# A change to a kernel

A Trainium2 kernel in raw Bass. Each change is traced through the code before it is run; then its result is given, and at the end why.

## The inputs

The reference program's inputs, by name, type and shape:

~~~text
L0_attn_X: float32 [1, 1024, 256]
L0_attn_Wq: float32 [256, 256]
L0_attn_Wk: float32 [256, 64]
L0_attn_Wv: float32 [256, 64]
L0_attn_Wo: float32 [256, 256]
L0_ffn_gate_weight: float32 [16, 256]
L0_ffn_expert_bias: float32 [16]
L0_ffn_gate_proj: float32 [16, 128, 256]
L0_ffn_up_proj: float32 [16, 128, 256]
L0_ffn_down_proj: float32 [16, 256, 128]
L0_ffn_shared_gate: float32 [128, 256]
L0_ffn_shared_up: float32 [128, 256]
L0_ffn_shared_down: float32 [256, 128]
L0_c: float32 [1, 256]
L0_wmod: float32 [256, 1536]
L1_attn_Wq: bfloat16 [4, 256, 256]
L1_attn_bq: bfloat16 [4, 256]
L1_attn_Wk: bfloat16 [4, 256, 256]
L1_attn_bk: bfloat16 [4, 256]
L1_attn_Wv: bfloat16 [4, 256, 256]
L1_attn_bv: bfloat16 [4, 256]
L1_attn_Wo: bfloat16 [4, 256, 256]
L1_attn_bo: bfloat16 [4, 256]
L1_ffn_gate_w: float32 [64, 256]
L1_ffn_gate_bias: float32 [64]
L1_ffn_w1: float32 [64, 64, 256]
L1_ffn_w2: float32 [64, 256, 64]
L1_ffn_shared_up: float32 [256, 256]
L1_ffn_shared_down: float32 [256, 256]
L1_c: float32 [1, 256]
L1_wmod: float32 [256, 1536]
~~~

## The kernel

This version passes the check below. Parts that the changes do not touch are left out, as marked.

~~~python
import concourse.bass as bass
from concourse import mybir
from concourse.alu_op_type import AluOpType as ALU
from contextlib import ExitStack
import itertools
import numpy as np
F32 = mybir.dt.float32
F32R = mybir.dt.float32r
BF16 = mybir.dt.bfloat16
I32 = mybir.dt.int32
ACT = mybir.ActivationFunctionType
AX = mybir.AxisListType
P = 128
T = 1024
D = 256
NJ = T // P
NC = D // P
HALF = 512
NH = T // HALF
BANKS = 8
EPS = 1e-5
HEADS, KV_HEADS, DH = 32, 8, 8
GQ = HEADS // KV_HEADS
# ... lines 24 to 28 left out
E0, G0, TOPG0, K0, SCALE0 = 16, 4, 2, 4, 2.5
E1, G1, TOPG1, K1, SCALE1 = 64, 8, 4, 6, 2.5
LAYERS = 4
class Order:
    def __init__(self, eng, sem):
        self.eng, self.sem, self.done, self.peak = eng, sem, 0, 0
    def mark(self, ins):
        ins.then_inc(self.sem, 1)
        self.done = self.done + 1
        return ins
    def settle(self):
        self.eng.wait_ge(self.sem, self.done)
    def link(self, ins):
        self.mark(ins)
        self.settle()
class Chip:
    def __init__(self, nc, ctx):
        self.nc, self.ctx = nc, ctx
        self.ps = ctx.enter_context(nc.psum_tensor("ps", [P, BANKS, HALF], F32))
        self.xT = self.sb("xT", [P, NC, T])
        self.h_hi = self.sb("h_hi", [P, NC, T], F32R)
        self.h_lo = self.sb("h_lo", [P, NC, T], F32R)
        self.ident = self.sb("ident", [P, P])
        self.mods = [self.sb(f"mod{i}", [P, 12]) for i in range(2)]
        self.part_sems = [self.sem("ln_" + s) for s in
                          ("tok", "rstd", "xna", "xnd", "back", "hi", "hf", "lo", "ord")]
        self.parts, self.turned_parts, self.marks = 0, 0, 0
        self.warm, self.warmed = self.sb("warm", [P, 16]), 0
    def sb(self, name, shape, dt=F32, ctx=None):
        return (ctx or self.ctx).enter_context(self.nc.sbuf_tensor(name, shape, dt))
    def sem(self, name):
        return self.ctx.enter_context(self.nc.semaphore(name))
    def keep_busy(self, bank, n, width=HALF):
        for _ in range(n):
            self.nc.tensor.matmul(self.ps[:, bank, 0:width], self.ident[:], self.xT[:, 0, 0:width], start=True, stop=True)
    def warm_up(self, function):
        self.nc.scalar.activation(self.warm[:, self.warmed:self.warmed + 1], self.ident[:, 0:1], function)
        self.warmed += 1
def mod_col(chip, layer, which, c):
# ... lines 68 to 75 stand in the diff
        self.c_act = chip.sb(n + "ca", [P, NC], ctx=ctx)
        self.tmp = chip.sb(n + "t", [P, 3, 2, NC], ctx=ctx)
        self.raw = chip.sb(n + "raw", [P, 6 * NC], ctx=ctx)
        self.w_in, self.c_done, self.act_done, self.mm_done, self.kept, self.ready, self.order_sem = (
# ... lines 80 to 86 stand in the diff
        act.wait_ge(self.c_done, 16)
# ... lines 88 to 110 stand in the diff
        order.link(nc.vector.tensor_scalar(minus, gates, -1.0, None, ALU.mult))
        order.mark(nc.vector.tensor_scalar(sign, sign, 2.0, -1.0, ALU.mult, ALU.add))
# ... lines 113 to 119 stand in the diff
        self.xn = chip.sb(n + "xn", [P, 4, D], ctx=ctx) if xn is None else xn
        self.hf = chip.sb(n + "hf", [P, NC, HALF], ctx=ctx) if hf is None else hf
        self.shared = hf is not None
        self.st = chip.sb(n + "st", [P, 4, 6], ctx=ctx)
        if pair is None:
            self.all_mv = chip.sb(n + "mv", [P, 4, 2], ctx=ctx)[:]
            self.all_small = [chip.sb(n + s, [P, 4], ctx=ctx)[:] for s in ("var", "r0", "r1", "rs", "nm")]
            own = slice(0, 4)
        else:
            self.all_mv, self.all_small = pair.mv[:], [a[:] for a in pair.small]
            own = slice(name * 4, name * 4 + 4)
        self.mv, self.small = self.all_mv[:, own, :], [a[:, own] for a in self.all_small]
class PairTiles:
    def __init__(self, chip, ctx):
        self.mv = chip.sb("lnp_mv", [P, 8, 2], ctx=ctx)
        self.small = [chip.sb("lnp_" + s, [P, 8], ctx=ctx) for s in ("var", "r0", "r1", "rs", "nm")]
class NormPart:
    STATS, INVERT = 9, 2 + 3 * RSQRT_STEPS
    def __init__(self, nc, chip, tiles, layer, shift, scale, half, token_banks, back_banks, inverts=1, loaded=None):
        self.nc, self.chip, self.layer, self.shift, self.scale, self.half = nc, chip, layer, shift, scale, half
        self.token_banks, self.back_banks = token_banks, back_banks
        self.xn, self.hf, self.st, self.mv = tiles.xn, tiles.hf, tiles.st, tiles.mv
        self.shared = tiles.shared
        self.var, _, _, self.rstd, self.nmr = tiles.small
        self.all_mv, self.all_small, self.inverts = tiles.all_mv, tiles.all_small, inverts
        self.base = chip.marks
        chip.marks += self.STATS + (self.INVERT if inverts else 0)
        self.k = chip.parts
        chip.parts += 1
        self.loaded, self.turned = loaded, chip.turned_parts
        chip.turned_parts += loaded is None
        (self.tok_ready, self.rstd_ready, self.xn_act, self.xn_dve, self.back_ready,
         self.hi_ready, self.hf_ready, self.lo_ready, self.order_sem) = chip.part_sems
    def order(self, dve):
        order = Order(dve, self.order_sem)
        order.done = self.base
# ... lines 156 to 160 left out
    def columns(self):
        return slice(self.half * HALF, (self.half + 1) * HALF)
# ... lines 163 to 179 left out
        nc, order = self.nc, self.order(dve)
# ... lines 181 to 190 left out
        nc, order = self.nc, self.order(dve)
# ... lines 192 to 196 left out
        for step in range(RSQRT_STEPS):
# ... lines 198 to 216 left out
    def finish_act(self, act):
        chip, nc = self.chip, self.nc
# ... lines 219 to 221 left out
        nc.scalar.activation(self.hf[:, 0, :], chip.ps[:, self.back_banks[0], :], ACT.Identity,
                             bias=mod_col(chip, self.layer, self.shift, 0),
                             scale=mod_col(chip, self.layer, self.scale, 0)).then_inc(self.hi_ready, 1)
        act.wait_ge(self.hi_ready, 3 * self.k + 1)
        for c in range(NC):
            if c:
                act.wait_ge(self.hf_ready, self.k + 1)
            nc.scalar.activation(chip.h_hi[:, c, self.columns()], self.hf[:, c, :], ACT.Copy).then_inc(self.hi_ready, 1)
    def finish_scale(self, dve):
        chip, nc = self.chip, self.nc
# ... lines 232 to 234 left out
        nc.vector.tensor_scalar(self.hf[:, 1, :], chip.ps[:, self.back_banks[1], :],
                                mod_col(chip, self.layer, self.scale, 1), mod_col(chip, self.layer, self.shift, 1),
                                ALU.mult, ALU.add).then_inc(self.hf_ready, 1)
    def finish_low(self, dve):
        chip, nc = self.chip, self.nc
        for c in range(NC):
            if c:
                dve.wait_ge(self.hf_ready, self.k + 1)
            dve.wait_ge(self.hi_ready, 3 * self.k + 2 + c)
# ... lines 244 to 253 stand in the diff
        block = ctx.enter_context(nc.Block())
        xv = x.rearrange("a (j p) d -> p (a j) d", p=P)
        @block.sync
        def _(sp):
            sp.dma_start(chip.ident[:], ident).then_inc(id_in, 16)
# ... lines 259 to 266 stand in the diff
            att.split(pool, mod.ready)
        @block.tensor
        def _(pe):
            pe.wait_ge(id_in, 16)
            for half in range(NH):
                pe.wait_ge(x_in[half], 16)
                for c in range(NC):
                    for q in range(4):
                        last = nc.tensor.transpose(chip.ps[:, half * NC + c, q * P:(q + 1) * P],
# ... lines 276 to 287 stand in the diff
            for half in range(NH):
# ... lines 289 to 297 stand in the diff
                part.finish_low(dve)
        @block.scalar
        def _(act):
            for half in range(NH):
                for c in range(NC):
                    act.wait_ge(turned, half * NC + c + 1)
                    nc.scalar.activation(chip.xT[:, c, half * HALF:(half + 1) * HALF], chip.ps[:, half * NC + c, :],
                                         ACT.Copy).then_inc(kept, 1)
            mod.activate(act)
            for part in parts:
                part.scale_act(act)
            act.wait_ge(mod.ready, 1)
            for part in parts:
                part.finish_act(act)
def three_parts(pe_out, nc, w_hi, w_lo, m_hi, m_lo, chunks, opens=True, closes=True):
    n = 3 * len(chunks)
    i = 0
    for k in chunks:
        for w, m in ((w_hi, m_hi), (w_hi, m_lo), (w_lo, m_hi)):
            last = nc.tensor.matmul(pe_out, w(k), m(k), start=(opens and i == 0), stop=(closes and i == n - 1))
            i += 1
    return last
class Attention0Weights:
    loaded = True
    def __init__(self, nc, chip, ctx, wq, wk, wv, output, rep_q, rep_k, lanes):
        self.nc = nc
        self.sources = (wq, 0, D), (wk, D, D + 64), (wv, D + 64, D + 128)
        self.constants = rep_q, rep_k, lanes
        self.raw = chip.sb("ap_w", [P, NC, D + 2 * 64], ctx=ctx)
        self.wd = [chip.sb(f"ap_wd{i}", [P, NC, 5, 2, 64], F32R, ctx) for i in range(2)]
        self.wv = [chip.sb(f"ap_wv{i}", [P, NC, 64], F32R, ctx) for i in range(2)]
        self.rk = output.out[:, 0:4, :].rearrange("p j (g n) -> p (j g) n", n=P)
        self.rk_r = chip.sb("ap_rk_r", [P, KV_HEADS, P], F32R, ctx)
        self.rq = chip.sb("ap_rq", [P, 2, P], ctx=ctx)
        self.lane = chip.sb("ap_lane", [P, 2], ctx=ctx)
        self.w_in, self.c_in, self.w_split, self.r_ready, self.v_zeroed, self.order_sem = (
            chip.sem("ap_" + s) for s in ("w", "c", "split", "r", "vz", "sord"))
    def load(self, sp):
        rep_q, rep_k, lanes = self.constants
        for w, a, b in self.sources:
            sp.dma_start(self.raw[:, :, a:b], w.rearrange("(k p) n -> p k n", p=P)).then_inc(self.w_in, 16)
        sp.dma_start(self.rk, rep_k).then_inc(self.c_in, 16)
        sp.dma_start(self.rq[:], rep_q).then_inc(self.c_in, 16)
        sp.dma_start(self.lane[:], lanes).then_inc(self.c_in, 16)
    def split(self, pool, repq_r, id_r, ident, columns_ready):
        nc, order = self.nc, Order(pool, self.order_sem)
        pool.wait_ge(self.w_in, 48)
# ... lines 345 to 357 left out
        pool.wait_ge(self.c_in, 48)
# ... lines 359 to 363 left out
class Attention0:
    loaded = True
    KREPS = 4
    def __init__(self, nc, chip, ctx, wq, wk, wv, output, rep_q, rep_k, lanes):
        self.nc, self.chip, self.output = nc, chip, output
        self.qT = chip.sb("a_qT", [P, 5, T], F32R, ctx)
        self.krep = chip.sb("a_krep", [P, self.KREPS, T], F32R, ctx)
        self.vall = chip.sb("a_vall", [P, KV_HEADS, NJ, QUAD], ctx=ctx)
        self.repq_r = chip.sb("a_repq_r", [P, 2, P], F32R, ctx)
        self.id_r = chip.sb("a_id_r", [P, P], F32R, ctx)
        self.kk = [chip.sb(f"a_kk{i}", [P, GQ, T], F32R, ctx) for i in range(2)]
        self.zeroed, self.kk_done = (chip.sem("a_" + s) for s in ("zeroed", "kk_done"))
        self.weights = Attention0Weights(nc, chip, ctx, wq, wk, wv, output, rep_q, rep_k, lanes)
    def clear_some(self, dve):
        self.nc.vector.memset(self.kk[0][:].bitcast(mybir.dt.uint32), 0).then_inc(self.zeroed, 1)
    def clear_rest(self, pool):
        self.nc.gpsimd.memset(self.vall[:], 0.0).then_inc(self.weights.v_zeroed, 1)
        self.nc.gpsimd.memset(self.kk[1][:].bitcast(mybir.dt.uint32), 0).then_inc(self.zeroed, 1)
        pool.wait_ge(self.weights.v_zeroed, 1)
# ... lines 383 to 392 stand in the diff
    KREPS = att.KREPS
    REP_STEP = 1
    SLOTS, LAG = 4, 2
    SCALE = float(DH) ** -0.5
    BLOCKS, BLOCKS_Q = GQ * NJ, GQ * NH
    SCORE_BANKS, MAX_BANKS, MAX_SIZE, PVB = (0, 2), (4, 6), (2, 1), 7
    QA_STEP, QB_STEP, TURN_STEP = 3, 6, 4
    TURN_LAST, OUT_TURN, OUT_PRODUCTS = 3, 4, 6
    ao = att.output
    with ExitStack() as ctx:
        qT, krep, vall, repq_r, id_r, out, kk = att.qT, att.krep, att.vall, att.repq_r, att.id_r, att.output.out, att.kk
        weights = att.weights
# ... lines 405 to 414 left out
        (score_full, score_free, max_full, max_free, m_ready, pv_mm, o_out, zeroed, job_done, order_sem) = (
            chip.sem("ac_" + s) for s in ("sful", "sfre", "mful", "mfre", "mrdy", "pv", "out", "zero", "job", "ord"))
# ... lines 417 to 463 left out
        def m_until(blocks):
            taken = []
            done = m_until.blocks
# ... lines 467 to 490 left out
        def _(pe):
# ... lines 492 to 503 left out
            def job(k):
                t, half = JOBS[k]
                cols = slice(half * HALF, (half + 1) * HALF)
# ... lines 507 to 510 left out
            def values_weights():
                bank = s_bank(("v", 0))
                for half in range(NH):
                    cols = slice(half * HALF, (half + 1) * HALF)
# ... lines 515 to 526 left out
            def keys(g):
                bank = s_bank(("rep", g))
                if g == 0:
                    pe.wait_ge(weights.r_ready, 1)
# ... lines 531 to 551 left out
            def max_blocks(x):
                bank = m_bank(x)
                for i in range(m_place[x][1]):
# ... lines 555 to 560 left out
                    if qh == 0 and j == 0 and half == 0:
                        pe.wait_ge(att.kk_done, g * GQ + 2 * pair + tile + 1)
# ... lines 563 to 572 left out
                                            kk[group_of(u)[0] % 2][rows, head_of(pair, tile), kt * P:(kt + 1) * P],
                                            qb[rows, u % 2, :], start=True, stop=True)
                last.then_inc(score_full, 1)
            def values(step):
# ... lines 577 to 582 stand in the diff
                for h in range(GQ):
                    last = nc.tensor.matmul(ps[h * QUAD:(h + 1) * QUAD, PVB, :], vall[:, group_of(u)[0], kt, :],
                                            probs[:, step % SLOTS, h, :], start=(kt == 0), stop=(kt == STEPS - 1),
                                            skip_group_check=True)
# ... lines 587 to 594 left out
            pe.wait_ge(weights.w_split, 1)
# ... lines 596 to 647 left out
        def _(act):
# ... lines 649 to 652 left out
            def values_out(u):
# ... lines 654 to 656 left out
                nc.scalar.activation(ot[:, u % 2, :], ps[:, PVB, :], ACT.Copy).then_inc(o_out, 1)
# ... lines 658 to 663 left out
            def keep_keys(g):
                n, slot, _, _ = s_place["rep", g]
                act.wait_ge(score_full, n + 1)
                if g >= KREPS:
                    act.wait_ge(att.kk_done, (g - KREPS + 1) * GQ)
# ... lines 669 to 699 left out
            for u in range(UNITS):
                for kt in range(STEPS):
                    step = u * STEPS + kt
# ... lines 703 to 708 left out
                    if step >= SLOTS:
                        act.wait_ge(pv_mm, step - SLOTS + 1)
# ... lines 711 to 720 left out
        def _(dve):
            order = Order(dve, order_sem)
            def join(k):
                t, half = JOBS[k]
                dve.wait_ge(score_free, s_place["job", k][0] + 1)
                nc.vector.scalar_tensor_tensor(qT[:, t, half * HALF:(half + 1) * HALF],
                                               hi[:, k % 2, :].bitcast(F32), lane[:, 0:1],
                                               ps[:, SCORE_BANKS[s_place["job", k][1]], :],
                                               ALU.mult, ALU.add).then_inc(job_done, 1)
# ... lines 730 to 752 left out
            def outputs(u):
# ... lines 754 to 757 left out
                order.link(nc.vector.reciprocal(rinv[:, u % 2], turned[:, :, :, DH]))
                cols = out[:, qh * 4:(qh + 1) * 4, g * (GQ * DH):(g + 1) * (GQ * DH)]
                nc.vector.tensor_tensor(cols.rearrange("p q (h d) -> p q h d", h=GQ), turned[:, :, :, 0:DH],
                                        rinv[:, u % 2].unsqueeze(3).to_broadcast([P, 4, GQ, DH]), ALU.mult)\
# ... lines 762 to 767 stand in the diff
                find_max(x)
                if i in AT_JOB:
                    join(AT_JOB[i])
            for u in range(UNITS):
# ... lines 772 to 782 left out
        def _(pool):
            pool.wait_ge(att.zeroed, 3)
            for g in range(KV_HEADS):
# ... lines 786 to 789 left out
                for h in (0, 2, 1, 3):
                    rows = slice(h * QUAD, (h + 1) * QUAD)
                    nc.gpsimd.tensor_copy(kk[g % 2][rows, h, :], krep[rows, g % KREPS, :]).then_inc(att.kk_done, 1)
                if g == 1:
                    pool.wait_ge(att.kk_done, 2 * GQ)
                    ao.split(pool, nc.gpsimd)
                    pool.wait_ge(ao.w_split, 1)
class Attention0Output:
    def __init__(self, nc, chip, ctx, wo):
        self.nc, self.chip, self.wo = nc, chip, wo
        self.out = chip.sb("a_out", [P, NJ, D], ctx=ctx)
        self.w_hi, self.w_lo = (chip.sb("ao_w" + s, [P, NC, D], F32R, ctx)[:] for s in "hl")
        self.hf = chip.sb("ao_hf", [P, NC, HALF], ctx=ctx)
        self.w_raw = self.hf[:, 0, :].rearrange("p (k n) -> p k n", k=NC)
        self.w_in, self.w_split, self.turned, self.hi_done, self.lo_done, self.mm, self.added, self.order_sem = (
            chip.sem("ao_" + s) for s in ("wi", "ws", "turned", "hi", "lo", "mm", "add", "ord"))
    def load(self, sp):
        sp.dma_start(self.w_raw, self.wo.rearrange("(k p) n -> p k n", p=P)).then_inc(self.w_in, 16)
    def split(self, eng, ops):
        order = Order(eng, self.order_sem)
        eng.wait_ge(self.w_in, 16)
        order.link(ops.tensor_copy(self.w_hi, self.w_raw))
        ops.tensor_tensor(self.w_lo, self.w_raw, self.w_hi.bitcast(F32), ALU.subtract).then_inc(self.w_split, 1)
    def columns(self, half):
        return slice(half * HALF, (half + 1) * HALF)
# ... lines 815 to 820 left out
    def keep_hi(self, eng, copy, half, banks):
        for c in range(NC):
            eng.wait_ge(self.turned, half * NC + c + 1)
            copy(self.chip.h_hi[:, c, self.columns(half)], self.chip.ps[:, banks[c], :]).then_inc(self.hi_done, 1)
# ... lines 825 to 830 left out
    def product(self, pe, half, c, banks):
        cols = self.columns(half)
        pe.wait_ge(self.w_split, 1)
        pe.wait_ge(self.lo_done, (half + 1) * NC)
        three_parts(self.chip.ps[:, banks[c], :], self.nc,
                    lambda k: self.w_hi[:, k, c * P:(c + 1) * P], lambda k: self.w_lo[:, k, c * P:(c + 1) * P],
                    lambda k: self.chip.h_hi[:, k, cols], lambda k: self.chip.h_lo[:, k, cols],
                    range(NC)).then_inc(self.mm, 1)
    def residual(self, dve, half, banks):
        for c in range(NC):
            cols = self.columns(half)
            dve.wait_ge(self.mm, half * NC + c + 1)
            self.nc.vector.scalar_tensor_tensor(self.chip.xT[:, c, cols], self.chip.ps[:, banks[c], :],
                                                mod_col(self.chip, 0, 2, c), self.chip.xT[:, c, cols],
                                                ALU.mult, ALU.add).then_inc(self.added, 1)
    def done(self, eng, half):
        eng.wait_ge(self.added, (half + 1) * NC)
def attention0_output(nc, chip, ao, parts, beside, exp, T_BANKS, M_BANKS):
    with nc.Block() as block:
# ... lines 850 to 856 left out
        def _(pool):
            pool.wait_ge(parts[0].rstd_ready, parts[0].k + 1)
# ... lines 859 to 872 left out
        def _(dve):
# ... lines 874 to 876 left out
            parts[0].finish_scale(dve)
            parts[1].stats(dve)
            parts[0].finish_low(dve)
        @block.scalar
        def _(act):
            ao.keep_hi(act, lambda dst, src: nc.scalar.activation(dst, src, ACT.Copy), 1, T_BANKS)
            parts[0].scale_act(act)
            parts[0].scale_rest(act)
            parts[0].finish_act(act)
# ... lines 886 to 894 stand in the diff
        self.raw, self.hi, self.lo = sb("w", [P, NC, E]), sb("wh", [P, NC, E], F32R), sb("wl", [P, NC, E], F32R)
        self.bias, self.tri = sb("b", [P, E]), sb("tri", [P, G, G])
        (self.w_in, self.b_in, self.w_split, self.split_order, self.logit_mm, self.sig_done, self.score_turned,
         self.bias_added, self.kept, self.cw_ready, self.turned, self.ready, self.order_sem) = (
            chip.sem(n + s) for s in ("w", "b", "ws", "so", "lg", "sg", "st", "ba", "kp", "cwr", "tu", "rdy", "ord"))
        self.name = n
    def extend(self, ctx):
        chip, E, G = self.chip, self.E, self.G
        ES, JG = E // G, NJ * G
        sb = lambda name, shape, dt=F32: chip.sb(self.name + name, shape, dt, ctx)
# ... lines 905 to 913 left out
    def load(self, sp):
        gate_w, gate_b, tri = self.sources
        E, G = self.E, self.G
        sp.dma_start(self.raw[:], gate_w.rearrange("(k p) n -> p k n", p=P)).then_inc(self.w_in, 16)
        sp.dma_start(self.bias[:], gate_b.rearrange("(a e) -> a e", a=1).to_broadcast([P, E])).then_inc(self.b_in, 16)
        sp.dma_start(self.tri[:], tri[:, 0:G, 0:G]).then_inc(self.b_in, 16)
    def split(self, pool):
        order = Order(pool, self.split_order)
        pool.wait_ge(self.w_in, 16)
        order.link(self.nc.gpsimd.tensor_copy(self.hi[:], self.raw[:]))
        self.nc.gpsimd.tensor_tensor(self.lo[:], self.raw[:], self.hi[:].bitcast(F32), ALU.subtract)\
            .then_inc(self.w_split, 1)
    def logits(self, pe, half):
# ... lines 927 to 933 stand in the diff
    def turn_scores(self, pe):
        for j in range(NJ):
            if j % 4 == 0:
                pe.wait_ge(self.sig_done, j // 4 + 1)
            last = self.nc.tensor.transpose(self.chip.ps[:, self.BANK, j * self.E:(j + 1) * self.E],
                                            self.scoreT[:, j * P:(j + 1) * P], self.chip.ident[0:self.E, 0:self.E])
        last.then_inc(self.score_turned, 1)
    def turn(self, pe):
        pe.wait_ge(self.cw_ready, 1)
        for j in range(NJ):
            last = self.nc.tensor.transpose(self.chip.ps[0:self.E, self.BANK + j // 4, (j % 4) * P:(j % 4 + 1) * P],
                                            self.cw[:, j, :], self.chip.ident[:])
            if j % 4 == 3:
                last.then_inc(self.turned, 1)
# ... lines 948 to 954 stand in the diff
        self.nc.scalar.activation(self.score[:],
                                  self.chip.ps[:, self.BANK, 0:NJ * self.E].rearrange("p (j e) -> p j e", j=NJ), ACT.Copy)\
            .then_inc(self.kept, 1)
    def choose(self, dve, between):
        nc, E, G, top, top_groups, top_k, scaling = (self.nc, self.E, self.G, self.top, self.top_groups,
                                                     self.top_k, self.scaling)
        ES, JG = E // G, NJ * G
        score, biased, bias, tri_t, gsum, gmask, gfill, cmp_a, cmp_b, masked, replaced, best, wsum, winv, cw = (
            self.score, self.biased, self.bias, self.tri, self.gsum, self.gmask, self.gfill, self.cmp_a, self.cmp_b,
            self.masked, self.replaced, self.best, self.wsum, self.winv, self.cw)
        order = Order(dve, self.order_sem)
# ... lines 966 to 969 left out
        tt(biased[:], turned, bias[:].unsqueeze(1).to_broadcast([P, NJ, E]), ALU.add).then_inc(self.bias_added, 1)
# ... lines 971 to 1022 left out
        dve.wait_ge(self.kept, 1)
# ... lines 1024 to 1029 left out
        tt(cw[:], masked[:], winv[:].unsqueeze(2).to_broadcast([P, NJ, E]), ALU.mult).then_inc(self.cw_ready, 1)
    def keep(self, dve):
        for half in range(NH):
            dve.wait_ge(self.turned, half + 1)
            self.nc.vector.tensor_copy(self.cwT[:, half * HALF:(half + 1) * HALF],
                                       self.chip.ps[0:self.E, self.BANK + half, :]).then_inc(self.ready, 1)
class Experts:
    loaded = False
    RAWS, CWS = 2, 4
    def __init__(self, nc, chip, ctx, tag, source, gated, n_plain, n_experts, slots, lag, looped, early, turn_after,
                 tail_ups, tail_downs, hold=None):
        self.nc, self.chip, self.source, self.gated = nc, chip, source, gated
        self.n_plain, self.n_experts, self.n_units = n_plain, n_experts, source.shape[0]
        self.slots, self.lag, self.early, self.turn_after = slots, lag, early, turn_after
        self.tail_ups, self.tail_downs = tail_ups, tail_downs
        self.ahead = n_plain + lag
        self.loop_end = self.n_units - tail_ups
        self.static = self.loop_end - looped * slots
        self.loops = looped
        self.ups = 2 if gated else 1
        self.wup = self.ups * NC * P
        self.wall = self.wup + D
        self.name = n = f"e{tag}_"
        self.raw = [chip.sb(f"{n}raw{i}", [P, self.wall], ctx=ctx) for i in range(self.RAWS)]
        self.w_hi, self.w_lo = [], []
        if hold is not None:
            places = [a[:].rearrange("p m c (s n) -> p (m c s) n", n=self.wall) for a in hold]
            self.w_hi, self.w_lo = ([place[:, i, :] for i in range(slots)] for place in places)
        self.add_slots(early, ctx)
        self.zero = chip.sb(n + "zero", [P, 1], ctx=ctx)
        self.w_in = [chip.sem(f"{n}win{i}") for i in range(self.RAWS)]
        self.w_split, self.down_mm, self.order_sem = (chip.sem(n + s) for s in ("ws", "dm", "po"))
# ... lines 1062 to 1085 left out
    def load_unit(self, sp, e, i, pos):
# ... lines 1087 to 1089 left out
        sp.dma_start(self.raw[slot][:], self.source[e]).then_inc(self.w_in[slot], 16)
    def split_unit(self, pool, order, e, i, pos):
# ... lines 1092 to 1095 left out
        order.done = e + 1
# ... lines 1097 to 1100 left out
        pool.wait_ge(self.w_in[raw_slot], round_ * 16 + 16)
        order.link(nc.gpsimd.tensor_tensor(w_hi[:], raw[:], self.zero[:].to_broadcast(list(raw.shape)), ALU.add))
        nc.gpsimd.tensor_tensor(w_lo[:], raw[:], w_hi[:].bitcast(F32), ALU.subtract).then_inc(self.w_split, 1)
    def load(self, sp):
        for e in range(self.RAWS):
            self.load_unit(sp, e, 0, e)
    def load_rest(self, sp):
        for e in range(self.RAWS, self.early + self.RAWS):
            self.load_unit(sp, e, 0, e)
    def split(self, pool):
        order = Order(pool, self.order_sem)
        order.link(self.nc.gpsimd.memset(self.zero[:], 0.0))
        for e in range(self.early):
            self.split_unit(pool, order, e, 0, e)
def experts(nc, chip, tag, exp, layer, router, begun, next_parts, beside=(), mod=None, out=None, a=None):
    NP, LAG, S, PRE, STATIC, CWS = exp.n_plain, exp.lag, exp.slots, exp.ahead, exp.static, exp.CWS
# ... lines 1117 to 1123 stand in the diff
        router.extend(ctx)
        if a is None:
            a = chip.sb(n + "a", [P, 2, HALF], ctx=ctx)
        t = chip.sb(n + "t", [P, S, 2, HALF], ctx=ctx)
        cwb = chip.sb(n + "cwb", [P, CWS, 2, HALF], ctx=ctx)
        hf = chip.sb(n + "hf", [P, RINGS, HALF], ctx=ctx)
        hh = chip.sb(n + "hh", [P, RINGS, HALF], F32R, ctx)
        hl = chip.sb(n + "hl", [P, RINGS, HALF], F32R, ctx)
        cw_dram = nc.dram_tensor(n + "cwd", (E, T), F32).ap()
        first_mm, up_mm, a_done, t_done, hf_done, hh_done, hl_done, cw_out, added = (
            chip.sem(n + s) for s in ("fm", "um", "a", "t", "hf", "hh", "hl", "cwo", "add"))
        cw_in = [chip.sem(f"{n}cwi{i}") for i in range(CWS)]
        if out is not None:
            turned, kept, kept_dve, stored = (chip.sem("s_" + s) for s in ("turned", "kept", "kd", "stored"))
# ... lines 1138 to 1164 left out
        def _(sp):
            for e in range(exp.early + exp.RAWS, PRE + 1):
                exp.load_unit(sp, e, 0, e)
            for half in range(NH):
                cols = slice(half * HALF, (half + 1) * HALF)
                sp.wait_ge(router.ready, half + 1)
                sp.dma_start(cw_dram[:, cols], router.cwT[:, cols]).then_inc(cw_out, 16)
# ... lines 1172 to 1186 left out
            if out is not None:
                for half in range(NH):
                    for i in range(2):
                        if (half, i) == (1, 0):
                            sp.wait_ge(kept_dve, 1)
                        else:
                            sp.wait_ge(kept, half * (NH - 1) + i + 1)
# ... lines 1194 to 1196 left out
        def low_part(eng, op, v, ring, source, hl_free):
            eng.wait_ge(hh_done, v + 1)
            if hl_free:
                eng.wait_ge(down_mm, v - (RINGS - 1))
            op(hl[:, ring, :], source, hh[:, ring, :].bitcast(F32), ALU.subtract).then_inc(hl_done, 1)
        @block.gpsimd
        def _(pool):
            order = Order(pool, exp.order_sem)
            if not gated:
                pool.wait_ge(router.cw_ready, 1)
# ... lines 1207 to 1210 left out
            pool.wait_ge(router.cw_ready, 1)
# ... lines 1212 to 1219 left out
        def _(pe):
            def up_of(e, slot, half, u, parity, waits):
                cols = slice(half * HALF, (half + 1) * HALF)
# ... lines 1223 to 1235 left out
            def down_of(slot, half, v, ring, first=False, last=False):
# ... lines 1237 to 1244 left out
                for c in range(NC):
                    mm = product(c, w_hi, hl, False, last)
                mm.then_inc(down_mm, 1)
# ... lines 1248 to 1250 left out
            def down(d, half):
                v = exp.down_index(d, half)
                down_of(d % S, half, v, v % RINGS, d == 0, d == n_units - 1)
            def body(e, i, pos):
                for half in range(2):
                    up_of(e, pos % S, half, e * 2 + half, half, True)
                    down_of((pos - LAG) % S, half, (e - LAG) * 2 + half, (2 * (pos - LAG) + half) % RINGS)
            for e in range(NP):
                up(e, 0)
# ... lines 1260 to 1274 stand in the diff
                begun.turn_back(pe)
                chip.keep_busy(0, 5, D)
                begun.done(pe)
                router.logits(pe, 1)
                up(0, 1)
                router.turn_scores(pe)
# ... lines 1281 to 1324 left out
        def _(act):
# ... lines 1326 to 1340 left out
            def high_part(v, ring, source, wait_on, count, hh_free):
                act.wait_ge(wait_on, count)
                if hh_free:
                    act.wait_ge(down_mm, v - (RINGS - 1))
                nc.scalar.activation(hh[:, ring, :], source, ACT.Copy).then_inc(hh_done, 1)
# ... lines 1346 to 1422 left out
        def _(dve):
# ... lines 1424 to 1458 left out
            def residual(half):
                d, cols = exp.down_index(n_units - 1, half), slice(half * HALF, (half + 1) * HALF)
# ... lines 1461 to 1535 left out
class Attention1Weights:
    loaded = False
    SCALE = float(D) ** -0.5
    def __init__(self, nc, chip, ctx, matrices, biases):
        self.nc, self.matrices, self.biases = nc, matrices, biases
        self.raw = chip.sb("b_wraw", [P, 4, NC, D], BF16, ctx)
        self.b_raw = chip.sb("b_braw", [P, 4, LAYERS, NC], BF16, ctx)
        self.w = chip.sb("b_w", [P, 2, NC, D], F32R, ctx)
        self.w_in, self.vo_in, self.b_in, self.w_ready = (chip.sem("b_" + s) for s in ("win", "voin", "bin", "wok"))
# ... lines 1545 to 1552 left out
    def load(self, sp):
        self.load_qk(sp, 0)
        for n, m in enumerate(self.biases):
            sp.dma_start(self.b_raw[:, n], m.rearrange("l p c -> p l c")).then_inc(self.b_in, 16)
        self.load_vo(sp, 0)
# ... lines 1558 to 1561 left out
def attention1(nc, chip, weights, before, after, router, exp, qk):
    ps = chip.ps
# ... lines 1564 to 1566 left out
    T_BANK, O_BANK = 4, 6
# ... lines 1568 to 1570 left out
    with ExitStack() as ctx:
# ... lines 1572 to 1587 left out
        w_in, vo_in, b_in, w_ready = weights.w_in, weights.vo_in, weights.b_in, weights.w_ready
# ... lines 1589 to 1619 left out
        def _(pe):
# ... lines 1621 to 1651 left out
            def layer(i, last_layer):
# ... lines 1653 to 1676 left out
                def values(half, c, first=0, last=NJ):
# ... lines 1678 to 1686 left out
                    mm = three_parts(ps[:, O_BANK + c, :], nc,
# ... lines 1688 to 1742 left out
        def _(act):
# ... lines 1744 to 1760 left out
            def layer(i, last_layer):
# ... lines 1762 to 1819 left out
        def _(dve):
            order = Order(dve, osem)
            MARKS = NJ
            def low(dst, psum, bias, hi, sem):
                nc.vector.scalar_tensor_tensor(dst, psum, bias, hi.bitcast(F32), ALU.add, ALU.subtract)\
                    .then_inc(sem, 1)
# ... lines 1826 to 1836 left out
            def low_fold(i, bank):
# ... lines 1838 to 1840 left out
                nc.vector.tensor_tensor(b_all[:, 3, i, :], ps[:, bank + 1, 0:NC], b_all[:, 3, i, :], ALU.add)                    .then_inc(vo_lo_done, 1)
# ... lines 1842 to 1850 left out
            def layer(i, last_layer):
# ... lines 1852 to 1866 left out
                def low_turned(j):
                    dve.wait_ge(t_hi, i * NJ + (j + 1))
                    cols = slice(j * P, (j + 1) * P)
                    nc.vector.tensor_tensor(pt_lo[:, :, cols],
                                            ps[:, T_BANK:T_BANK + 2, :].rearrange("p b (k q) -> p (b k) q", q=P),
                                            pt_hi[:, :, cols].bitcast(F32), ALU.subtract).then_inc(t_lo, 1)
# ... lines 1873 to 1876 left out
                def residual(half, c):
                    dve.wait_ge(o_mm, LAST * OB + (half * NC + c + 1))
                    nc.vector.scalar_tensor_tensor(chip.xT[:, c, halfcols(half)], ps[:, O_BANK + c, :],
                                                   mod_col(chip, 1, 2, c), chip.xT[:, c, halfcols(half)],
                                                   ALU.mult, ALU.add).then_inc(o_lo, 1)
# ... lines 1882 to 1944 left out
def two_adaln_layers_kernel(nc: bass.Bass, x, c0, wmod0, wq0, wk0, wv0, wo0, router0, router_bias0, experts0,
                            c1, wmod1, wq1, bq1, wk1, bk1, wv1, bv1, wo1, bo1, router1, router_bias1, experts1,
                            ident, rep_q, rep_k, lanes, tri, out):
    with ExitStack() as ctx:
        chip = Chip(nc, ctx)
        with ExitStack() as stage:
            output = Attention0Output(nc, chip, stage, wo0)
            tiles = [NormTiles(chip, stage, half + 2, output.out[:, half * 4:(half + 1) * 4, :], output.hf)
                     for half in range(NH)]
# ... lines 1954 to 1972 stand in the diff
                begun = parts[1]
                parts = [NormPart(nc, chip, tiles[0], 1, 0, 1, 0, (6, 7), (0, 2)),
                         NormPart(nc, chip, tiles[1], 1, 0, 1, 1, (4, 5), (6, 7))]
                experts(nc, chip, "0", exp, 0, router, begun, parts, (weights,), mod)
            qk = [chip.sb("b_qk" + s, [P, 2, NC, T], F32R, stage) for s in "hl"]
            router = Router(nc, chip, stage, "1", router1, router_bias1, tri, E1, G1, TOPG1, K1, SCALE1)
            exp = Experts(nc, chip, stage, "1", experts1, False, experts1.shape[0] - E1 // 2, E1, 8, 5, 3, 8, 5, 0, 4, qk)
            begun = parts[1]
            parts = [NormPart(nc, chip, tiles[0], 1, 3, 4, 0, (4, 5), (0, 2)),
# ... lines 1982 to 1985 left out
def shape_constants():
# ... lines 1987 to 2001 left out
    tri = np.broadcast_to(np.tril(np.ones((8, 8), np.float32), -1), (P, 8, 8)).copy()
# ... lines 2003 to 2009 left out
def squared_weights(w1, w2, s_up, s_down):
# ... lines 2011 to 2013 left out
    down = np.concatenate([s_down.T.reshape(-1, i, D), w2.transpose(0, 2, 1)]).reshape(-1, P, D)
    return np.ascontiguousarray(np.concatenate([up, down], axis=2))
def kernel(**inputs):
# ... lines 2017 to 2019 left out
    cols = lambda v: v.reshape(NC, P).T
# ... lines 2021 to 2042 left out
~~~

## The check

Each version is built for the chip and then run in the instruction-level simulator with its race detector on. The run must end, and the outputs must be finite and agree with the reference within bounds. A version can fail by a data race, a semaphore race, a deadlock, NaN or inf, wrong values, a read of memory that it has not written, or a refusal by the build. The simulator fills memory that was never written with NaN and refuses most reads of bytes that still belong to an earlier tile. The race detector takes semaphore waits and drains, with what follows from them, as order. Queue order serves between TensorE's matmuls and transposes, except in the row-tile case below; on another engine it does not order a compute instruction's write after an earlier compute instruction's read, whatever the distance. It also counts as data races, when nothing orders them, two engines on one PSUM bank and 32-partition quadrant, reads included; two matmuls from different row tiles of one tiling mode into one bank and quadrant; and two Pool instructions in which different Q7 cores both read or both write the same 16 partitions, the cores being counted from each operand's start partition. A wait on an engine's compute instruction covers its earlier compute instructions. Most reads of SBUF or PSUM bytes last written under another tensor's name are refused, padding included.

## Change 1, to the kernel above

~~~diff
--- before.py
+++ after.py
@@ -68,8 +68,9 @@
     return chip.mods[layer][:, which * NC + c:which * NC + c + 1]
 class Modulation:
     loaded = False
-    def __init__(self, nc, chip, ctx, layer, c_cols, wmod):
+    def __init__(self, nc, chip, ctx, layer, c_cols, wmod, cut=0):
         n = f"mo{layer}_"
+        self.cut = cut
         self.nc, self.chip, self.mod, self.c_cols, self.wmod = nc, chip, chip.mods[layer], c_cols, wmod
         self.w = chip.sb(n + "w", [P, NC, 6 * D], ctx=ctx)
         self.c_in = chip.sb(n + "c", [P, NC], ctx=ctx)
@@ -80,7 +81,15 @@
             chip.sem(n + s) for s in ("w_in", "c_in", "act", "mm", "kept", "ready", "ord"))
     def load(self, sp):
         sp.dma_start(self.c_in[:], self.c_cols).then_inc(self.c_done, 16)
-        sp.dma_start(self.w[:], self.wmod.rearrange("(k p) n -> p k n", p=P)).then_inc(self.w_in, 16)
+        if self.cut:
+            self.load_kinds(sp, range(self.cut))
+        else:
+            self.load_kinds(sp, range(6))
+    def load_rest(self, sp):
+        self.load_kinds(sp, range(self.cut, 6))
+    def load_kinds(self, sp, kinds):
+        cols = slice(kinds.start * D, kinds.stop * D)
+        sp.dma_start(self.w[:, :, cols], self.wmod.rearrange("(k p) n -> p k n", p=P)[:, :, cols]).then_inc(self.w_in, 16)
     def split(self, pool):
         pass
     def activate(self, act):
@@ -88,23 +97,31 @@
         self.nc.scalar.activation(self.c_act[:], self.c_in[:], ACT.Silu).then_inc(self.act_done, 1)
     def products(self, pe, bank, kinds=range(6)):
         pe.wait_ge(self.act_done, 1)
-        pe.wait_ge(self.w_in, 16)
+        pe.wait_ge(self.w_in, 32 if self.cut and kinds.stop == 6 else 16)
         for m in range(kinds.start * NC, kinds.stop * NC):
             for k in range(NC):
                 last = self.nc.tensor.matmul(self.chip.ps[:, bank, m:m + 1], self.w[:, k, m * P:(m + 1) * P],
                                              self.c_act[:, k:k + 1], start=(k == 0), stop=(k == NC - 1))
-        if kinds.stop == 6:
+        if kinds.stop in (self.cut, 6):
             last.then_inc(self.mm_done, 1)
     def keep(self, act, bank):
         act.wait_ge(self.mm_done, 1)
         self.nc.scalar.activation(self.raw[:], self.chip.ps[:, bank, 0:6 * NC], ACT.Copy).then_inc(self.kept, 1)
+    def columns_first(self, dve, source):
+        order = Order(dve, self.order_sem)
+        dve.wait_ge(self.mm_done, 1)
+        order.link(self.nc.vector.tensor_copy(self.mod[:, 0:2 * NC], source[:, 0:2 * NC]))
+        self.nc.vector.tensor_scalar(self.mod[:, NC:2 * NC], self.mod[:, NC:2 * NC], 1.0, None, ALU.add)\
+            .then_inc(self.ready, 1)
+        dve.wait_ge(self.ready, 1)
     def columns(self, dve, source, done):
-        nc, tmp = self.nc, self.tmp
+        nc, tmp, cut = self.nc, self.tmp, self.cut
         order = Order(dve, self.order_sem)
-        dve.wait_ge(done, 1)
-        order.link(nc.vector.tensor_copy(self.mod[:], source))
+        order.done = 1 if cut else 0
+        dve.wait_ge(done, 2 if cut else 1)
+        order.link(nc.vector.tensor_copy(self.mod[:, cut * NC:], source[:, cut * NC:]))
         by_kind = self.mod[:].rearrange("p (w c) -> p w c", c=NC)
-        scales, gates = by_kind[:, 1::3, :], by_kind[:, 2::3, :]
+        scales, gates = by_kind[:, 4:5, :] if cut else by_kind[:, 1::3, :], by_kind[:, 2::3, :]
         sign, size, minus = (tmp[:, i] for i in range(3))
         order.mark(nc.vector.tensor_scalar(scales, scales, 1.0, None, ALU.add))
         order.mark(nc.vector.tensor_scalar(sign, gates, 0.0, None, ALU.is_ge))
@@ -113,7 +130,7 @@
         order.link(nc.vector.tensor_tensor(size, gates, minus, ALU.max))
         order.link(nc.vector.tensor_scalar(size, size, 0.25, None, ALU.max))
         nc.vector.tensor_tensor(gates, sign, size, ALU.mult).then_inc(self.ready, 1)
-        dve.wait_ge(self.ready, 1)
+        dve.wait_ge(self.ready, 2 if cut else 1)
 class NormTiles:
     def __init__(self, chip, ctx, name, xn=None, hf=None, pair=None):
         n = f"ln{name}_"
@@ -244,10 +261,12 @@
             nc.vector.tensor_tensor(chip.h_lo[:, c, self.columns()], self.hf[:, c, :],
                                     chip.h_hi[:, c, self.columns()].bitcast(F32), ALU.subtract)\
                 .then_inc(self.lo_ready, 1)
+    def bank_read(self, eng):
+        eng.wait_ge(self.hf_ready, self.k + 1)
     def done(self, eng):
         eng.wait_ge(self.lo_ready, NC * self.k + NC)
-def first_norm(nc, chip, xt, parts, x, ident, att, mod):
-    MOD_BANK, FILL_BANK = 0, 4
+def first_norm(nc, chip, xt, parts, x, ident, att, mod, rest_bank):
+    MOD_BANK = 0
     with ExitStack() as ctx:
         x_in = [chip.sem(f"fl_x{i}") for i in range(NH)]
         id_in, turned, kept = (chip.sem("fl_" + s) for s in ("id", "turned", "kept"))
@@ -259,8 +278,10 @@
             for half in range(NH):
                 sp.dma_start(xt[:, half * 4:(half + 1) * 4, :], xv[:, half * 4:(half + 1) * 4, :])\
                     .then_inc(x_in[half], 16)
-            for weights in (mod, att):
-                weights.load(sp)
+            mod.load(sp)
+            att.load(sp)
+            mod.load_rest(sp)
+            att.output.load(sp)
         @block.gpsimd
         def _(pool):
             att.clear_rest(pool)
@@ -276,12 +297,11 @@
                                                    xt[:, half * 4 + q, c * P:(c + 1) * P], chip.ident[:])
                     last.then_inc(turned, 1)
             pe.wait_ge(kept, 1)
-            chip.keep_busy(FILL_BANK, 4, D)
-            mod.products(pe, MOD_BANK)
+            mod.products(pe, MOD_BANK, range(mod.cut))
             for part in parts:
                 part.turn_back(pe)
-            pe.wait_ge(kept, NH * NC)
-            chip.keep_busy(NH * NC - 1, 3)
+            parts[1].bank_read(pe)
+            mod.products(pe, rest_bank, range(mod.cut, 6))
         @block.vector
         def _(dve):
             att.clear_some(dve)
@@ -289,9 +309,9 @@
                 dve.wait_ge(x_in[half], 16)
                 parts[half].stats(dve)
             parts[-1].invert(dve)
+            mod.columns_first(dve, chip.ps[:, MOD_BANK, 0:6 * NC])
             for part in parts:
                 part.scale_dve(dve)
-            mod.columns(dve, chip.ps[:, MOD_BANK, 0:6 * NC], mod.mm_done)
             for part in parts:
                 part.finish_scale(dve)
             for part in parts:
@@ -383,10 +403,9 @@
         self.nc.gpsimd.memset(self.vall[:, :, :, DH:DH + 1], 1.0).then_inc(self.zeroed, 1)
     def load(self, sp):
         self.weights.load(sp)
-        self.output.load(sp)
     def split(self, pool, columns_ready):
         self.weights.split(pool, self.repq_r, self.id_r, self.chip.ident, columns_ready)
-def attention0_heads(nc, chip, att, norm, T_BANKS, M_BANKS):
+def attention0_heads(nc, chip, att, norm, mod, T_BANKS, M_BANKS):
     ps = chip.ps
     UNITS, STEPS = KV_HEADS * NH, NJ
     LEAD = 10
@@ -577,6 +596,8 @@
                 if step < 0:
                     return
                 u, kt = divmod(step, STEPS)
+                if step == 0:
+                    pe.wait_ge(mod.ready, 2)
                 pe.wait_ge(score_free, exps_done(u, kt))
                 if kt == 0 and u:
                     pe.wait_ge(o_out, u)
@@ -762,6 +783,7 @@
                     .then_inc(max_free, 1)
             nc.vector.memset(m4[:].bitcast(mybir.dt.uint32), 0).then_inc(zeroed, 1)
             dve.wait_ge(zeroed, 1)
+            mod.columns(dve, ps[:, PVB, 0:6 * NC], mod.mm_done)
             for k in range(2 * NH):
                 join(k)
             for i, x in enumerate(lead_blocks):
@@ -886,9 +908,11 @@
 class Router:
     loaded = False
     BANK = 6
-    def __init__(self, nc, chip, ctx, tag, gate_w, gate_b, tri, n_experts, n_groups, top_groups, top_k, scaling):
+    def __init__(self, nc, chip, ctx, tag, gate_w, gate_b, tri, n_experts, n_groups, top_groups, top_k, scaling,
+                 second_bank=7):
         self.nc, self.chip, self.sources, E, G = nc, chip, (gate_w, gate_b, tri), n_experts, n_groups
         self.E, self.G, self.top_groups, self.top_k, self.scaling = E, G, top_groups, top_k, scaling
+        self.logit_banks = self.BANK, second_bank
         ES, JG = E // G, NJ * G
         n = f"r{tag}_"
         sb = lambda name, shape, dt=F32: chip.sb(n + name, shape, dt, ctx)
@@ -927,7 +951,7 @@
         chip, E = self.chip, self.E
         pe.wait_ge(self.w_split, 1)
         cols = slice(half * HALF, (half + 1) * HALF)
-        three_parts(chip.ps[0:E, self.BANK + half, :], self.nc,
+        three_parts(chip.ps[0:E, self.logit_banks[half], :], self.nc,
                     lambda k: self.hi[:, k, :], lambda k: self.lo[:, k, :],
                     lambda k: chip.h_hi[:, k, cols], lambda k: chip.h_lo[:, k, cols],
                     range(NC)).then_inc(self.logit_mm, 1)
@@ -948,7 +972,7 @@
     def scores(self, act, half):
         act.wait_ge(self.logit_mm, half + 1)
         self.nc.scalar.activation(self.scoreT[:, half * HALF:(half + 1) * HALF],
-                                  self.chip.ps[0:self.E, self.BANK + half, :], ACT.Sigmoid)\
+                                  self.chip.ps[0:self.E, self.logit_banks[half], :], ACT.Sigmoid)\
             .then_inc(self.sig_done, 1)
     def keep_scores(self, act):
         act.wait_ge(self.bias_added, 1)
@@ -1117,7 +1141,7 @@
     gated, n_units, UPS, WUP, END = exp.gated, exp.n_units, exp.ups, exp.wup, exp.loop_end
     TU, TD = exp.tail_ups, exp.tail_downs
     w_hi, w_lo, w_split, down_mm, E = exp.w_hi, exp.w_lo, exp.w_split, exp.down_mm, exp.n_experts
-    RINGS, MOD_BANK = 4, 1
+    RINGS, MOD_BANK = 4, router.BANK + 1
     n = f"e{tag}_"
     with ExitStack() as ctx:
         exp.add_slots(S, ctx)
@@ -1260,15 +1284,16 @@
             if gated:
                 begun.turn_back(pe)
                 router.logits(pe, 0)
+                mod.products(pe, MOD_BANK, range(0, 3))
                 begun.done(pe)
                 router.logits(pe, 1)
-                mod.products(pe, MOD_BANK, range(0, 3))
+                down(0, 0)
                 router.turn_scores(pe)
-                down(0, 0)
                 up(0, 1)
                 mod.products(pe, MOD_BANK, range(3, 6))
+                down(0, 1)
                 pe.wait_ge(mod.kept, 1)
-                down(0, 1)
+                chip.keep_busy(MOD_BANK, 4, D)
                 router.turn(pe)
             else:
                 router.logits(pe, 0)
@@ -1954,19 +1979,20 @@
             with ExitStack() as inner:
                 att = Attention0(nc, chip, inner, wq0, wk0, wv0, output, rep_q, rep_k, lanes)
                 with ExitStack() as start:
-                    mod = Modulation(nc, chip, start, 0, c0, wmod0)
+                    mod = Modulation(nc, chip, start, 0, c0, wmod0, cut=2)
                     xt = chip.sb("x_tok", [P, NJ, D], ctx=start)
                     pair = PairTiles(chip, start)
                     parts = [NormPart(nc, chip, NormTiles(chip, start, half, pair=pair), 0, 0, 1, half,
                                       None, (6, 7) if half else (4, 5), inverts=2 * half, loaded=xt)
                              for half in range(NH)]
-                    first_norm(nc, chip, xt, parts, x, ident, att, mod)
+                    first_norm(nc, chip, xt, parts, x, ident, att, mod, BANKS - 1)
                 parts = [NormPart(nc, chip, tiles[0], 0, 3, 4, 0, (5, 6), (7, 4)),
                          NormPart(nc, chip, tiles[1], 0, 3, 4, 1, (1, 3), (1, 3))]
-                attention0_heads(nc, chip, att, parts[0], (4, 5), (6, 4))
+                attention0_heads(nc, chip, att, parts[0], mod, (4, 5), (6, 4))
             weights = Attention1Weights(nc, chip, stage, (wq1, wk1, wv1, wo1), (bq1, bk1, bv1, bo1))
             with ExitStack() as inner:
-                router = Router(nc, chip, inner, "0", router0, router_bias0, tri, E0, G0, TOPG0, K0, SCALE0)
+                router = Router(nc, chip, inner, "0", router0, router_bias0, tri, E0, G0, TOPG0, K0, SCALE0,
+                                second_bank=1)
                 exp = Experts(nc, chip, inner, "0", experts0, True, experts0.shape[0] - E0, E0, 4, 2, 2, 2, 0, 2, 3)
                 mod = Modulation(nc, chip, inner, 1, c1, wmod1)
                 attention0_output(nc, chip, output, parts, (router, mod), exp, (0, 1), (2, 3))
~~~

### Trace

1. The diff, in order.
- `Modulation.__init__` gains `cut`.
- `load` sends columns of `w` for kinds 0..cut-1 (or all 6). `load_rest` sends kinds cut..5. Both increment `w_in` by 16.
- `products` waits on `w_in` for 16, or for 32 for the last part of a cut load. `mm_done` is incremented at `kinds.stop in (self.cut, 6)`.
- `columns_first` is new: mod columns 0:4, `order_sem`, `ready`.
- `columns` starts at `order.done = 1`, waits for 2, and writes columns 4:12 and `tmp`. It ends on `ready` 2.
- `NormPart.bank_read` waits on `hf_ready`.
- `first_norm`: the load order becomes mod, att, mod rest, output. The fillers go. The rest products go to `rest_bank` 7. `columns_first` stands before `scale_dve`.
- Heads: the DVE calls `mod.columns` on bank 7, and `values(0)` waits for `mod.ready` 2.
- Router: half 1 logits go to `second_bank` (1 for layer 0, 7 by default).
- `experts`: `MOD_BANK` becomes 7, and the PE order changes with a filler in bank 7.
- Caller: `cut=2`, and `mod` passed to the heads.

2. The split load. With cut 2, D 256, `load_kinds(range(0, 2))` moves columns 0:512 and `load_kinds(range(2, 6))` moves 512:1536. The slices are disjoint and together cover 1536. `products(range(2))` reads `m` 0..3, columns 0..511, all from the first DMA. The rest reads `m` 4..11, columns 512..1535. The regions match the intended waits.

3. Do the counts prove which DMA landed? The sync queue issues c, x half 0, x half 1, mod kinds 0..1 (`w_in` +16), the six DMAs of `self.weights.load(sp)`, then mod kinds 2..5 (`w_in` +16), then output. The printed block has no sync wait between the two `w_in` DMAs, and `weights.load` is printed whole with none. The PE then waits:
`pe.wait_ge(self.w_in, 32 if self.cut and kinds.stop == 6 else 16)`, which is 16 for `range(2)`. Both DMAs can be in flight at that wait.

4. Is there an order between two DMAs of one queue? The Trainium skill's DMA page says completion is not FIFO per issuing engine. It adds that with two DMAs in flight on one semaphore, engine completions of the later one can fill the count of the earlier one. For example, 15 increments from the first and 1 from the second give 16 while one share of the first is missing. The six DMAs between make this unlikely in time but order nothing. The wait for 16 can therefore be met by different increments. The wait for 32 is sound, since only both full DMAs give 32.

5. Does another wait of the PE close this? Before `products` come `id_in`, `x_in[half]`, `kept` 1 and `act_done` 1. `act_done` follows `c_done` 16, a different DMA. None covers the first weights DMA or holds back the second. The kernel's neighbours differ: `x_in` has one semaphore per half, `pool.wait_ge(self.w_in, 48)` takes the sum of all three, and expert raws have one semaphore per slot. The race stands.

6. `mm_done`, `ready` and `order_sem`. Cut 2: stop 2 gives `mm_done` 1, stop 6 gives 2. `columns_first` waits for 1; its link makes `order_sem` 1, and `ready` becomes 1. `columns` waits for 2, starts at 1 and ends `ready` 2. For cut 0, stop 3 gives no increment and stop 6 gives 1, as before. The numbers agree.

7. Deadlock in `first_norm`? The PE runs the first products before `turn_back`. The DVE runs `columns_first`, which needs only `mm_done` 1, then `scale_dve`. The ACT copies and `activate` come before `scale_act`. `bank_read` needs `hf_ready` 2 for part 1 (k = 1), produced by `finish_scale` of part 1, after the PE's `turn_back`. No cycle appears in the printed lines.

8. PSUM in `first_norm`. Bank 0 is overwritten after `pe.wait_ge(kept, 1)`, which is the read of bank 0. Bank 7 is `back_banks[1]` of part 1. Its reader increments `hf_ready`, so the rest products follow that read.

9. Bank 7 in the heads. The DVE reads it with `mm_done` 2. `values(0)` waits for `mod.ready` 2, after that read, and score and max banks are 0 to 6. Unprinted PE lines might use bank 7 earlier; that stays open.

10. `tmp` after `start` closes. `self.tmp` was allocated in `start`, which has exited when the heads allocate their own tensors, yet `mod.columns` writes and reads it there. Its bytes may then belong to a heads tensor. If that is `probs`, ACT writes come after DVE maxima, which follow `columns`. If it is `hi`, an ACT write for job 0 is unordered with it. The allocations at lines 405 to 414 are left out, so the overlap cannot be placed. Each part of `tmp` is written before it is read. A possible later fault, not certain.

11. `columns` operands. `by_kind[:, 4:5, :]` is `[P, 1, 2]`, the MLP scale. Kind 1 had its +1 in `columns_first`, with `order.link` before the in-place op. Gates are kinds 2 and 5. The values agree, and the DVE may read PSUM.

12. Experts 0. Logits half 0 go to bank 6, mod to bank 7, logits half 1 to bank 1 after `begun.done`, covering its (1, 3) banks. `turn_scores` waits for both `sig_done` before `up(0, 1)`. `down(0, 0)` now precedes that wait; its banks are left out. The filler and `router.turn` use bank 7 after `mod.kept` 1.

13. Weighing. The first fault met is in the first block: `w_in` 16 awaited while two DMAs that both increment it are in flight. It rests on printed lines and does not depend on values. The `tmp` overlap comes later and depends on unseen addresses. The forecast is a report of a semaphore race on `mo0_w_in`.

Verdict before the run: it fails with a semaphore race (chance of passing: 10 in 100).

### Result

The version failed with a semaphore race.

~~~text
SemaphoreRace: PE (I-111) waits for semaphore $125 mo0_w_in >= 16, which can be met by SP (I-56) (incremented it to 16) and also by SP (I-63) (incremented it to 32): on hardware the wait may pass after either.
~~~

## Trying a fix

Steps 3 to 5 found this: PE I-111 waits for `mo0_w_in` >= 16, while SP I-56 (to 16) and I-63 (to 32) are both in flight. `load_rest` must issue only after 16, needing no new semaphore. Step 10's closed `tmp` moves to the idle, equal-sized `chip.mods[1]`.

~~~diff
--- before.py
+++ after.py
@@ -76,5 +76,8 @@
         self.c_in = chip.sb(n + "c", [P, NC], ctx=ctx)
         self.c_act = chip.sb(n + "ca", [P, NC], ctx=ctx)
-        self.tmp = chip.sb(n + "t", [P, 3, 2, NC], ctx=ctx)
+        if cut:
+            self.tmp = chip.mods[1][:].rearrange("p (i g c) -> p i g c", i=3, g=2)
+        else:
+            self.tmp = chip.sb(n + "t", [P, 3, 2, NC], ctx=ctx)
         self.raw = chip.sb(n + "raw", [P, 6 * NC], ctx=ctx)
         self.w_in, self.c_done, self.act_done, self.mm_done, self.kept, self.ready, self.order_sem = (
@@ -87,4 +90,5 @@
             self.load_kinds(sp, range(6))
     def load_rest(self, sp):
+        sp.wait_ge(self.w_in, 16)
         self.load_kinds(sp, range(self.cut, 6))
     def load_kinds(self, sp, kinds):
~~~

The second increment of `w_in` now comes after all sixteen counts of the first DMA, so 16 has one meaning and 32 stays sound. The sync queue waits only on its own earlier DMA, which closes no cycle. `chip.mods[1]` holds 12 floats, just what `tmp` needs, and is likely unused until layer 1. The remaining risk is a use of bank 7 in left-out lines of the heads or experts; a pass is more likely than not. Chance of passing: 77 in 100.

The patched version passed the check.

The run confirms the patched version under the check; it was not run on a chip. The new wait cures the fault but adds more order than needed: the rest of the weights and `output.load` wait for the first weights to land. "must issue only after 16" is false: a second semaphore for `load_rest` would keep both DMAs in flight. The `tmp` hunk is unproven alone; calling `chip.mods[1]` idle guesses at left-out lines.

## Why change 1 failed

The rule is on the Trainium skill's DMA page: completion is not FIFO per issuing engine, and each DMA engine's increment lands separately. A count reached while two DMAs that share a semaphore are in flight does not say which has landed. The same page reports stale partitions from such sharing on trn2, so the matmuls for kinds 0 and 1 could read weights not yet landed; that harm was not run here. Before the change one DMA filled all of `w`, so 16 had one meaning.

The trace in hindsight. Steps 3 and 4 decided it, and step 5 ruled out a covering wait. Step 3 has the order wrong in one detail: "The sync queue issues c, x half 0, x half 1". The `c_cols` DMA is the first line of `mod.load`, so the order is x half 0, x half 1, c, kinds 0 and 1. The six DMAs between are right: three sources and three constants.

Step 10's `tmp` doubt rested on left-out allocations. The failing run reported only the semaphore race, and the patched version moves `tmp` to `chip.mods[1]`, so no run shows whether the old place was a fault. Steps 9 and 12 also left places open on unprinted lines. The patched version keeps the printed code of both and passed, so the check found no fault there.

To carry over. When one DMA is split in two that increment the same semaphore, check that the second part's increments are ordered after every wait for the first part's count, or after all the increments that such a wait counts. If they are ordered after neither, that count does not prove which part landed. The patched version has the second kind of order: the PE may still run its wait for 16 while the second DMA is in flight, and 16 proves that the first has landed.
